# A change to a kernel

A Trainium2 kernel in Tile. Each change is traced through the code before it is run; then its result is given, and at the end why.

## The inputs

The reference program's inputs, by name, type and shape:

~~~text
L0_attn_x: float32 [2, 1024, 128]
L0_attn_ln_scale: float32 [128]
L0_attn_ln_bias: float32 [128]
L0_attn_wq: float32 [128, 128]
L0_attn_wk: float32 [128, 128]
L0_attn_wv: float32 [128, 128]
L0_ffn_gate_W: float32 [128, 8]
L0_ffn_W1: float32 [8, 128, 64]
L0_ffn_b1: float32 [8, 64]
L0_ffn_W2: float32 [8, 64, 128]
L0_ffn_b2: float32 [8, 128]
L0_ffn_Ws1: float32 [128, 64]
L0_ffn_bs1: float32 [64]
L0_ffn_Ws2: float32 [64, 128]
L0_ffn_bs2: float32 [128]
L0_ffn_route_scale: float32 []
L1_attn_Wq: float32 [128, 1024]
L1_attn_Wk: float32 [128, 512]
L1_attn_Wv: float32 [128, 512]
L1_attn_Wo: float32 [1024, 128]
L1_ffn_scale: float32 [128]
L1_ffn_gate_w: float32 [16, 128]
L1_ffn_gate_b: float32 [16]
L1_ffn_mlp1_w: float32 [16, 256, 128]
L1_ffn_mlp1_b: float32 [16, 256]
L1_ffn_mlp2_w: float32 [16, 128, 128]
L1_ffn_mlp2_b: float32 [16, 128]
~~~

## The kernel

This version passes the check below. Parts that the changes do not touch are left out, as marked.

~~~python
import math
from collections import Counter, defaultdict
from itertools import islice
from contextlib import ExitStack, contextmanager
import concourse.bass as bass
import concourse.tile as tile
from concourse import mybir
from concourse.masks import make_identity
F32 = mybir.dt.float32
F32R = mybir.dt.float32r
I32 = mybir.dt.int32
AF = mybir.ActivationFunctionType
ALU = mybir.AluOpType
AX = mybir.AxisListType
PE = mybir.EngineType.PE
PSUM = bass.MemoryType.PSUM
DRAM = bass.MemoryType.DRAM
D = 128
B = 2
T = 1024
NCHUNK = 4
CH = 512
TPC = 4
ORDER = """
# ... lines 25 to 28 left out
APART = (3, 7, 14, 15, 22, 23, 26, 27, 30, 31)
INV_SQRT_D = 1.0 / float(D) ** 0.5
def cols(t, w=128):
    return slice(t * w, (t + 1) * w)
def run(*gens):
    for g in gens:
        for _ in g:
            pass
class Side:
    def __init__(self, net=None):
        self.q = []
        self.net = net
    def add(self, gen):
        self.q.append(gen)
    def step(self, n=1):
        while n > 0 and self.q:
            with ExitStack() as ctx:
                if self.net is not None:
                    for ins in self.net.marks.values():
                        ctx.enter_context(self.net.tc.issue_after(ins.ins))
                if next(self.q[0], self) is self:
                    self.q.pop(0)
                else:
                    n -= 1
    def drain(self):
        while self.q:
            self.step()
class Net:
    def __init__(self, tc, aps):
        self.tc = tc
        self.nc = tc.nc
        self.a = aps
    def pool(self, ctx, name, bufs=1, space=None, side=None):
        kw = {} if space is None else {"space": space}
        if space is not DRAM:
            kw["reuse_waits"] = "tile"
        if side is not None:
            kw["side"] = side
        return ctx.enter_context(self.tc.tile_pool(name=name, bufs=bufs, **kw))
    def setup(self, ctx):
# ... lines 69 to 76 left out
        self.tok = self.pool(ctx, "tok", 2)
        self.hl = self.pool(ctx, "hl", 1)
        self.dram = self.pool(ctx, "dram", 2, DRAM)
        self.pst = self.pool(ctx, "pst", 3, PSUM)
        self.psy = self.pool(ctx, "psy", 1, PSUM)
        self.x = [self.const.tile([128, TPC, D], F32, name=f"x_{c}") for c in range(NCHUNK)]
        xin = self.a["x"].rearrange("(c t p) d -> c p t d", p=128, t=TPC)
# ... lines 84 to 86 left out
        self.ident = self.const.tile([128, 128], F32, name="ident")
        make_identity(nc, self.ident)
        ones = self.tok.tile([128, CH], F32, tag="xT", name="ones")
        nc.vector.memset(ones, 1.0)
        self.zero = self.const.tile([128, 1], F32, name="zero")
        nc.vector.memset(self.zero, 0.0)
        self.ones_r = self.const.tile([128, 128], F32R, name="ones_r")
        nc.vector.tensor_copy(self.ones_r, ones[:, 0:128])
        self.ones = ones
    def pt(self, shape, name):
        return self.pst.tile(shape, F32, tag="t", name=name)
    def rsqrt(self, v, n, name):
        nc = self.nc
        y = self.small.tile([128, n], F32, tag="rsy", name=f"rs_{name}")
        w = self.small.tile([128, n], F32, tag="rsw", name=f"rw_{name}", bufs=1)
        nc.vector.tensor_single_scalar(w.bitcast(I32), v.bitcast(I32), 1, ALU.logical_shift_right)
        nc.vector.tensor_scalar(y.bitcast(I32), w.bitcast(I32), -1.0, float(0x5F3759DF), ALU.mult, ALU.add)
        for _ in range(3):
            nc.vector.tensor_mul(w, y, y)
            nc.vector.scalar_tensor_tensor(w, w, -0.5, v, ALU.mult, ALU.mult)
            nc.vector.scalar_tensor_tensor(y, w, 1.5, y, ALU.add, ALU.mult)
        return y
    def stats(self, srcs, name):
        nc = self.nc
        n = len(srcs)
        st = self.small.tile([128, n, nc.vector.BN_STATS_DIM], F32, tag="bnst", name=f"bs_{name}", bufs=1)
        mv = self.small.tile([128, n, 2], F32, tag="bnmv", name=f"mv_{name}", bufs=2)
        for i, src in enumerate(srcs):
            nc.vector.bn_stats(st[:, i, :], src)
            nc.vector.bn_aggr(mv[:, i, :], st[:, i, :])
            if i % 2 == 1:
                yield
        return mv
    def layer_norm(self, dsts, srcs, name, mul=1.0, eps=1e-5):
        nc = self.nc
        n = len(srcs)
        mv = yield from self.stats(srcs, name)
        v = self.small.tile([128, n], F32, tag="rsv", name=f"rv_{name}")
# ... lines 125 to 133 left out
    def split(self, dst, src, lo=None):
        nc = self.nc
        k = nc.scalar.copy(dst[0], src)
        self.low_part = (lo or nc.vector).tensor_sub(dst[1], src, dst[0].bitcast(F32))
        return k
    def mm3(self, out, lhs, rhs, start=True, stop=True):
        for i, (l, r) in enumerate(((0, 0), (0, 1), (1, 0))):
            self.nc.tensor.matmul(out, lhsT=lhs[l], rhs=rhs[r], start=start and i == 0, stop=stop and i == 2)
    def transposes(self, dst, src):
        for t in range(TPC):
            self.nc.tensor.transpose(dst[:, cols(t)], src[:, t, :], self.ident)
    def attn0(self, ctx, cb, side_plan):
        nc, a = self.nc, self.a
        NG = 4
        wp = self.pool(ctx, "a0w")
        self.hot_r = wp.tile([128, CH], F32R, name="hot_r")
# ... lines 150 to 154 left out
        def weight(name):
            return [wp.tile([128, 128], F32, name=name)] + [
                wp.tile([128, 128], F32R, name=f"{name}{i}") for i in range(2)
            ]
        wq, wk_, wq0, wk0 = (weight(x) for x in ("wq", "wk", "wq0s", "wk0s"))
        wv = wp.tile([128, 128], F32, name="wv")
        lnT = wp.tile([128, 2], F32, name="lnT")
        hm = wp.tile([128, 5], F32, name="hmask")
        mexp = [wp.tile([128, TPC, 128], F32R, name=f"mexp{i}") for i in range(2)]
        id_r = [wp.tile([128, 128], F32R, name=f"id_r{i}") for i in range(2)]
        lnsb = wp.tile([128, 2, D], F32, name="lnsb")
# ... lines 166 to 178 left out
        KS = [big[b].tile([128, NG, T], F32R, name=f"KS_{b}") for b in range(B)]
        V = [[big[b].tile([128, 4, 16, 32], F32, name=f"V_{b}_{i}") for i in range(2)] for b in range(B)]
        scratch = {}
        for k, c in [(0, 0), (1, 0), (1, 1), (0, 1), (1, 2), (1, 3), (0, 2), (0, 3)]:
            scratch[c, k] = self.dram.tile([NG, 4, 32, CH], F32, tag="a0d", name=f"{'qk'[k]}d_{c}", bufs=8)
        def ones_rows(cks):
            for c, k in cks:
                nc.sync.dma_start(out=scratch[c, k][:, :, 24:32, :], in_=self.hot_r.bitcast(F32))
            yield
# ... lines 188 to 192 left out
        def constants():
            with behind("lo"):
                for b in range(B):
                    for i in range(2):
                        nc.gpsimd.memset(V[b][i][:, :, :, 8:9], 1.0)
                nc.gpsimd.tensor_copy(id_r[0], self.ident)
                nc.gpsimd.tensor_scalar_mul(id_r[1], self.ident, hm[:, 4:5])
            for x in mexp:
                nc.scalar.copy(x.rearrange("p t r -> p (t r)"), zero.to_broadcast([128, CH]))
            yield
        xns, xTs = {}, {}
        after = {}
        def behind(name):
            return self.tc.issue_after(after[name].ins)
        def ln_stats(cs):
            n = TPC * len(cs)
            st = self.small.tile([128, n, nc.vector.BN_STATS_DIM], F32, tag="bnst", name=f"bs_a0_{cs[0]}", bufs=1)
            mv = self.small.tile([128, n, 2], F32, tag="bnmv", name=f"mv_a0_{cs[0]}", bufs=2)
            for i, c in enumerate(cs):
                for t in range(TPC):
                    k = i * TPC + t
                    nc.vector.bn_stats(st[:, k, :], self.x[c][:, t, :])
                    nc.vector.bn_aggr(mv[:, k, :], st[:, k, :])
                yield mv
        def ln_scale(cs, mv):
            n = TPC * len(cs)
            v = self.small.tile([128, n], F32, tag="rsv", name=f"rv_a0_{cs[0]}")
            nc.vector.tensor_scalar(v, mv[:, :, 1], 1.000001, 1e-11, ALU.mult, ALU.add)
            rs = self.rsqrt(v, n, f"a0_{cs[0]}")
            nm = self.small.tile([128, n], F32, tag="rsn", name=f"rn_a0_{cs[0]}", bufs=2)
            after["nm"] = nc.vector.scalar_tensor_tensor(nm, mv[:, :, 0], -1.0, rs, ALU.mult, ALU.mult)
            for i, c in enumerate(cs):
                lnp[c] = (mv, rs, nm, i * TPC)
        lnp = {}
        def prep_xn(c, act=range(TPC)):
            mv, rs, nm, k = lnp[c]
            xn = xns[c] = self.tok.tile([128, TPC, D], F32, tag="xn", name=f"xn0_{c}")
            for t in range(TPC):
                src = self.x[c][:, t, :]
                j = slice(k + t, k + t + 1)
                if t in act:
                    self.marks["L"] = nc.scalar.activation(
                        xn[:, t, :], src, AF.Identity, bias=nm[:, j], scale=rs[:, j]
                    )
                else:
                    after["xn"] = nc.vector.tensor_scalar(xn[:, t, :], src, mv[:, k + t, 0:1], rs[:, j], ALU.subtract, ALU.mult)
            yield
        def prep_x0(c):
            tp = self.pt([128, CH], f"tp0_{c}")
            self.transposes(tp, xns[c])
            xT = self.tok.tile([128, CH], F32, tag="xT", name=f"xT0_{c}")
            xh = [self.hl.tile([128, CH], F32R, tag=f"fh{k}", name=f"xT{k}_{c}", bufs=3) for k in range(2)]
            self.marks["L"] = nc.scalar.activation(xh[0], tp, AF.Identity, bias=lnT[:, 1:2], scale=lnT[:, 0:1])
            nc.vector.tensor_scalar(xT, tp, lnT[:, 0:1], lnT[:, 1:2], ALU.mult, ALU.add)
            after["x"] = nc.vector.tensor_sub(xh[1], xT, xh[0].bitcast(F32))
            xTs[c] = (xT, xh)
            yield
        def prep_x(c, lo=None):
            tp = self.pt([128, CH], f"tp0_{c}")
            self.transposes(tp, xns[c])
            xT = self.tok.tile([128, CH], F32, tag="xT", name=f"xT0_{c}")
            self.marks["L"] = nc.scalar.activation(xT, tp, AF.Identity, bias=lnT[:, 1:2], scale=lnT[:, 0:1])
            yield
            xh = [self.hl.tile([128, CH], F32R, tag=f"fh{k}", name=f"xT{k}_{c}", bufs=3) for k in range(2)]
            self.marks["L"] = self.split(xh, xT, lo)
            after["lo"] = self.low_part
            xTs[c] = (xT, xh)
            yield
        def prep_q(c):
            p = self.pt([128, CH], f"pq_{c}")
            self.mm3(p, wq[1:], xTs[c][1])
            hl = [wk.tile([128, CH], F32R, tag=f"hl{k}", name=f"q{k}_{c}", bufs=4 - k) for k in range(2)]
            self.marks["L"] = self.split(hl, p)
            store(hl, (0, 0, 1), c, 0)
            if c == 0:
                loads.append((self.u0, lambda: qload(c)))
            yield
        def qload(c):
            if c > 0:
                QM[c] = wk.tile([128, NG, CH], F32R, tag="QM", name=f"QM_{c}")
            bands(QM[c], scratch[c, 0], 0 if c else 1)
        def banded(dst, w, c, k):
            p = self.pt([128, CH], f"pb{k}_{c}")
            for l, r in ((0, 0), (1, 0)):
                nc.tensor.matmul(p, lhsT=w[1 + l], rhs=xTs[c][1][r], start=l == 0, stop=False)
            return lambda: banded_low(p, dst, w, c, k)
        def banded_low(p, dst, w, c, k):
            nc.tensor.matmul(p, lhsT=w[1], rhs=xTs[c][1][1], start=False, stop=True)
            t = wk.tile([128, CH], F32R, tag="bt", name=f"bt{k}_{c}")
            self.marks["L"] = nc.scalar.activation(t, p, AF.Identity, bias=hm[:, 2 * k + 1 : 2 * k + 2], scale=hm[:, 2 * k : 2 * k + 1])
            after["b"] = nc.vector.tensor_sub(dst, p, t.bitcast(F32))
        def store(hl, order, c, k):
            d = scratch[c, k]
            for i, w in enumerate(order):
                self.marks["D"] = nc.sync.dma_start(out=d[:, :, 8 * i : 8 * i + 8, :], in_=hl[w].bitcast(F32))
            return d
        def bands(dst, d, g0):
            nc.sync.dma_start(out=dst[:, g0:].bitcast(F32), in_=d[g0:].rearrange("g j r t -> (j r) g t"))
        def prep_k(c):
            p = self.pt([128, CH], f"pk_{c}")
            self.mm3(p, wk_[1:], xTs[c][1])
            hl = [wk.tile([128, CH], F32R, tag=f"hl{k}", name=f"k{k}_{c}", bufs=4 - k) for k in range(2)]
            self.marks["L"] = self.split(hl, p)
            d = store(hl, (0, 1, 0), c, 1)
            (loads if c < 2 else late).append(
                (self.u0, lambda: bands(KS[c // 2][:, :, cols(c % 2, CH)], d, 1 if c < 2 else 0))
            )
            yield
        loads, late = [], []
        def prep_v(c):
            xT = xTs[c][0]
            p = self.pt([128, CH], f"pv_{c}")
            for t in range(TPC):
                nc.tensor.matmul(p[:, cols(t)], lhsT=xT[:, cols(t)], rhs=wv, start=True, stop=True)
            self.marks["L"] = nc.scalar.copy(
                V[c // 2][c % 2][:, :, :, 0:8], p.rearrange("p (t h d) -> p t h d", t=4, h=16)
            )
            yield
        def prep_res(c):
            xn = xns[c]
            with ExitStack() as ctx:
                ctx.enter_context(behind("lo"))
                nc.gpsimd.tensor_mul(xn, xn, lnsb[:, 0:1, :].to_broadcast([128, TPC, D]))
                nc.gpsimd.tensor_add(xn, xn, lnsb[:, 1:2, :].to_broadcast([128, TPC, D]))
                nc.gpsimd.tensor_add(self.x[c], self.x[c], xn)
            yield
        def prep_b(c, w, k, dst):
            banded(dst, w, c, k)()
            yield
        def weights0():
            with self.tc.issue_after(self.marks["D"].ins):
                self.ffn0_weights()
            yield
        QM = {}
        mxs = {}
        sts = []
        QX = {}
        def s_unit(n, t, h, pr):
            c, g = groups[n]
            if n not in mxs:
                mxs[n] = self.small.tile([128, 2, 4, TPC], F32, tag="mx", name=f"mx_{n}", bufs=3)
            ps = ps_s.tile([128, 2, CH], F32, tag="s", name=f"s_{n}_{t}_{h}_{pr}")
            for k in range(2):
                r = slice(32 * (2 * pr + k), 32 * (2 * pr + k) + 24)
                with ExitStack() as ctx:
                    if len(sts) > 5:
                        ctx.enter_context(self.tc.issue_after(sts[-5].ins))
                    self.last_s = nc.tensor.matmul(
                        ps[:, k, :], lhsT=QM[c][r, g, cols(t)], rhs=KS[c // 2][r, g, cols(h, CH)], start=True, stop=True
                    )
                if k == 0:
                    yield
            with behind("nm"):
                self.marks["V"] = nc.vector.tensor_reduce(
                    mxs[n][:, h, 2 * pr : 2 * pr + 2, t : t + 1], ps, AX.X, ALU.max, negate=True
                )
        def dense(ps, k):
            for _ in range(k):
                nc.tensor.matmul(ps, lhsT=self.ones_r, rhs=self.hot_r, start=True, stop=True)
        def s_finish(n):
            m = mxs.pop(n)
            x = mexp[n % 2]
            nc.vector.tensor_tensor(
                x.rearrange("p t (j r) -> p j t r", j=4)[:, :, :, 24], m[:, 0], m[:, 1], ALU.min
            )
            def row():
                c, g = groups[n]
                ps = self.pt([128, CH], f"qx_{n}")
                nc.tensor.matmul(ps, lhsT=id_r[1], rhs=QM[c][:, g, :], start=True, stop=False)
                for t in range(TPC):
                    nc.tensor.matmul(ps[:, cols(t)], lhsT=x[:, t, :], rhs=id_r[0], start=False, stop=t == 3)
                QX[n] = wk.tile([128, CH], F32R, tag="QX", name=f"QX_{n}", bufs=3)
                nc.scalar.copy(QX[n], ps)
            due[now[0] + 4].append(row)
        pairs = [None, None]
        sts.clear()
        def st_unit(n, kt, j, wide=False):
            c, g = groups[n]
            if j % 2 == 0:
                pairs[0] = ptp.tile([128, 2, CH], F32, tag="pt", name=f"pt_{n}_{kt}_{j}")
                pairs[1] = ps_s.tile([128, 2, CH], F32, tag="s", name=f"stw_{n}_{kt}_{j}") if wide else None
            e = pairs[0][:, j % 2, :]
            w = pairs[1]
            ps = self.pt([128, CH], f"st_{n}_{kt}_{j}") if w is None else w[:, j % 2, :]
            sts.append(
                nc.tensor.matmul(
                    ps, lhsT=KS[c // 2][32 * j : 32 * j + 25, g, cols(kt)], rhs=QX[n][32 * j : 32 * j + 25, :],
                    start=True, stop=True,
                )
            )
            if w is None:
                self.marks["A"] = nc.scalar.activation(e, ps, AF.Exp, scale=INV_SQRT_D)
            elif j % 2 == 1:
                self.marks["A"] = nc.scalar.activation(pairs[0], w, AF.Exp, scale=INV_SQRT_D)
            return e
        avs = {}
        def av_half(n, kt, i, es):
            c, g = groups[n]
            if (kt, i) == (0, 0):
                avs[n] = self.psy.tile([128, CH], F32, tag="y", name=f"av_{n}")
            q = cols(i, 256)
            def av(j):
                return nc.tensor.matmul(
                    avs[n][cols(j, 32), q], lhsT=V[c // 2][kt // 4][:, kt % 4, 4 * g + j, :], rhs=es[j][:, q],
                    start=kt == 0 and i == 0, stop=kt == 7 and i == 1, tile_position=(0, 32 * j),
                )
            if (kt, i) == (0, 0) and n % 4 == 0:
                dense(avs[n], BURST)
            first = av(3)
            with self.tc.issue_after(first.ins):
                for j in (2, 1, 0):
                    av(j)
        def av_finish(n):
            o = wk.tile([128, CH], F32, tag="avs", name=f"avs_{n}", bufs=1)
            nc.scalar.copy(o, avs.pop(n))
            due[now[0] + 5].append(lambda: av_add(n, o))
        def av_add(n, o):
            c, g = groups[n]
            tp = self.pt([128, CH], f"avt_{n}")
            for t in range(TPC):
                nc.tensor.transpose(tp[:, cols(t)], o[:, cols(t)], self.ident)
            tv = tp.rearrange("p (m e) -> p m e", e=32)
            rz = self.small.tile([128, 16], F32, tag="rz", name=f"rz_{n}")
            nc.vector.reciprocal(rz, tv[:, :, 8])
            ov = self.small.tile([128, 16, 8], F32, tag="ov", name=f"ov_{n}", bufs=1)
            nc.vector.tensor_mul(ov, tv[:, :, 0:8], rz.unsqueeze(2).to_broadcast([128, 16, 8]))
            self.nx[("a0", c)] += 1
            xs = self.x[c][:, :, cols(g, 32)]
            nc.gpsimd.tensor_add(xs, xs, ov.rearrange("p (t h) e -> p t (h e)", t=4))
        groups = [(c, g) for c in range(NCHUNK) for g in range(NG)]
        s_stream = [(n, t, h, pr) for n in range(16) for t in range(TPC) for h in range(2) for pr in range(2)]
        s_stream[:16] = [(0, t, h, pr) for h in range(2) for t in range(TPC) for pr in range(2)]
        t_stream = [(n, kt, j) for n in range(16) for kt in range(8) for j in range(4)]
        LEAD = 19
        BURST = 5
        AVLAG = 4
        hot = self.psy.tile([128, CH], F32, tag="y", name="hot")
        manual = self.tc.manual_schedule(engines={PE})
        manual.__enter__()
        dense(hot, 20)
        for mv in ln_stats((0,)):
            ln_scale((0,), mv)
        run(prep_xn(0, (1, 3)))
        st123 = ln_stats((1, 2, 3))
        with behind("xn"):
            next(st123)
        run(prep_x0(0))
        with behind("x"):
            next(st123)
            mv = next(st123)
        with self.tc.issue_after(self.marks["L"].ins):
            for w in (wk_, wq):
                self.split(w[1:], w[0], nc.gpsimd)
        dense(hot, 4)
        QM[0] = wk.tile([128, NG, CH], F32R, tag="QM", name="QM_0")
        low = [
            banded(QM[0][:, 0, :], wq0, 0, 0),
            banded(KS[0][:, 0, cols(0, CH)], wk0, 0, 1),
        ]
        for f in low:
            f()
        dense(hot, 8)
        with behind("b"), self.tc.issue_after(self.marks["L"].ins):
            ln_scale((1, 2, 3), mv)
            run(prep_xn(1))
        x1, x2, x3 = (prep_x(c, nc.gpsimd) for c in (1, 2, 3))
        lead = {
            0: (1, prep_k(0)),
            1: (2, prep_q(0)),
            2: (2, x1),
            3: (1, x1, prep_v(0), constants(), prep_res(0), prep_res(1)),
            4: (4,),
            5: (1, prep_b(1, wk0, 1, KS[0][:, 0, cols(1, CH)])),
            6: (1, prep_k(1), prep_xn(2)),
            7: (1, prep_v(1)),
            8: (1, prep_q(1)),
            9: (4, x2),
            10: (2, x2, prep_xn(3)),
            11: (1, prep_k(2)),
            12: (1, prep_q(2)),
            13: (2, x3),
            14: (2, x3, prep_res(2), prep_res(3)),
            15: (1, prep_k(3)),
            16: (1, prep_q(3)),
            17: (1, prep_v(2)),
            18: (1, prep_v(3)),
        }
        side = Side(self)
        def warm(k):
            with self.tc.issue_after(self.last_s.ins):
                dense(hot, k)
        def s_gen():
            for n, t, h, pr in s_stream:
                yield from s_unit(n, t, h, pr)
                if (t, h, pr) == (3, 1, 1):
                    s_finish(n)
                yield
        sg = s_gen()
        now = [0]
        due = defaultdict(list)
        def tick():
            for f in due.pop(now[0], ()):
                f()
            now[0] += 1
        at = defaultdict(list)
        for n in range(16):
            for i in range(16):
                at[32 * n + 3 + AVLAG + (2 * i + 2 if i < 8 else 2 * i)].append((n, i // 2, i % 2))
        with manual_end(manual):
            for u in range(2 * LEAD):
                next(sg)
                self.u0 = u
                if u % 2 == 1:
                    k, *gens = lead[u // 2]
                    for g in gens:
                        side.add(islice(g, 1))
                        side.drain()
                    warm(k)
                while loads and loads[0][0] + 3 <= u:
                    with self.tc.issue_after(self.marks["D"].ins):
                        loads.pop(0)[1]()
                tick()
            while loads:
                loads.pop(0)[1]()
            es = {}
            over = False
            plan = {24: weights0, **side_plan}
            u = 0
            while at or due:
                if u in (8, 136, 264):
                    qload(u // 128 + 1)
                if u in (40, 60):
                    late.pop(0)[1]()
                if u in plan:
                    side.add(plan[u]())
                if over:
                    if u % 2 == 0:
                        side.step(2 if u % 4 == 0 else 1)
                elif u % (4 if u < 160 else 10 if u < 300 else 6) == 2 and side.q:
                    side.step()
                if u == 160:
                    assert not side.q
                if u < 9 and u % 2 == 0:
                    warm(2)
                if u < len(t_stream):
                    es[t_stream[u]] = st_unit(*t_stream[u], over)
                over = next(sg, True) is True
                for n, kt, i in at.pop(u, ()):
                    av_half(n, kt, i, [es[n, kt, j] for j in range(4)])
                    if (kt, i) == (7, 1):
                        due[now[0] + 1].append(lambda n=n: av_finish(n))
                        if n == 7:
                            cb.close()
                tick()
                u += 1
            side.drain()
    def topk(self, sc, k, E, name):
        nc = self.nc
        n = sc.shape[1]
        idx = self.idx[:, 0:E].unsqueeze(1).to_broadcast([128, n, E])
        s1 = self.small.tile([128, n, 1], F32, tag="tk1", name=f"tk1_{name}")
        eq = self.small.tile([128, n, E], F32, tag="tk2", name=f"tk2_{name}", bufs=2)
        work = self.small.tile([128, n, E], F32, tag="tk3", name=f"tk3_{name}", bufs=2)
        sel = self.small.tile([128, n, E], F32, tag="tk4", name=f"tk4_{name}", bufs=2)
        first = self.small.tile([128, n, 1], F32, tag="tk5", name=f"tk5_{name}")
        for i in range(k):
            cur = sc if i == 0 else work
            m = first if i == 0 else s1
            nc.vector.tensor_reduce(m, cur, AX.X, ALU.max)
            nc.vector.tensor_tensor(eq, cur, m.to_broadcast([128, n, E]), ALU.is_equal)
            nc.vector.tensor_mul(eq, eq, idx)
            nc.vector.tensor_reduce(s1, eq, AX.X, ALU.max)
            nc.vector.tensor_tensor(eq, eq, s1.to_broadcast([128, n, E]), ALU.is_equal)
            if i + 1 < k:
                nc.vector.scalar_tensor_tensor(work, eq, -3.0e38, cur, ALU.mult, ALU.add)
            if i == 0:
                nc.vector.tensor_copy(sel, eq)
            else:
                nc.vector.tensor_add(sel, sel, eq)
            yield
        return sel, first
    def normalise(self, w, E, name):
        nc = self.nc
        n = w.shape[1]
        s = self.small.tile([128, n, 1], F32, tag="nrm", name=f"nrm_{name}")
        nc.vector.tensor_reduce(s, w[:, :, 0:E], AX.X, ALU.add)
        nc.vector.reciprocal(s, s)
        nc.vector.tensor_mul(w[:, :, 0:E], w[:, :, 0:E], s.to_broadcast([128, n, E]))
    def ffn0_weights(self):
        nc, a = self.nc, self.a
        wp = self.f0wp
        ld = nc.sync.dma_start
        self.f0gw = wp.tile([128, 8], F32, name="f0gw")
        self.f0w1 = [wp.tile([128, 576], F32, name="f0w1")] + [wp.tile([128, 576], F32R, name=f"f0w1{i}") for i in range(2)]
        self.f0b1 = wp.tile([128, 5], F32, name="f0b1")
        self.f0w2 = wp.tile([128, 5, 128], F32, name="f0w2")
        self.f0rs = wp.tile([128, 1], F32, name="f0rs")
        self.idx = self.const.tile([128, 16], F32, name="idx")
        ld(out=self.f0w1[0], in_=a["f0w1"])
        ld(out=self.f0gw, in_=a["f0gw"])
        ld(out=self.f0b1, in_=a["f0b1"])
        ld(out=self.f0w2, in_=a["f0w2"])
        ld(out=self.f0rs, in_=a["f0rs"].to_broadcast([128, 1]))
        ld(out=self.idx, in_=a["idx"].to_broadcast([128, 16]))
        self.split(self.f0w1[1:], self.f0w1[0], nc.gpsimd)
        self.f0st = {}
    def ffn0_front(self, *cs):
        nc = self.nc
        E = 8
        n = TPC * len(cs)
        name = f"f0_{cs[0]}"
        assert all(self.nx[("a0", c)] == 4 for c in cs)
        xls = [self.tok.tile([128, TPC, D], F32, tag="xn", name=f"f0xl_{c}") for c in cs]
        yield from self.layer_norm(
            [xl[:, t, :] for xl in xls for t in range(TPC)], [self.x[c][:, t, :] for c in cs for t in range(TPC)], name
        )
        def pt(shape, name):
            if self.psu is not None:
                return self.psu.tile(shape, F32, tag="v", name=name, bufs=1)
            return self.pt(shape, name)
        xTs, xhs = [], []
        for c, xl in zip(cs, xls):
            tp = pt([128, CH], f"f0tp_{c}")
            self.transposes(tp, xl)
            xT = self.tok.tile([128, CH], F32, tag="xT", name=f"f0T_{c}")
            nc.scalar.copy(xT, tp)
            xTs.append(xT)
            yield
        for c, xT in zip(cs, xTs):
            xh = [self.hl.tile([128, CH], F32R, tag=f"fh{k}", name=f"f0x{k}_{c}", bufs=3) for k in range(2)]
            self.split(xh, xT)
            xhs.append(xh)
            yield
        lg = pt([128, n, E], f"f0lg_{cs[0]}")
        for i, xT in enumerate(xTs):
            for t in range(TPC):
                nc.tensor.matmul(lg[:, TPC * i + t, :], lhsT=xT[:, cols(t)], rhs=self.f0gw, start=True, stop=True)
        sc = self.small.tile([128, n, E], F32, tag="f0sc", name=f"sc_{name}", bufs=2)
        nc.scalar.activation(sc, lg, AF.Exp, scale=-1.0)
        yield
        nc.vector.tensor_scalar(sc, sc, 1.0, None, ALU.add)
        nc.vector.reciprocal(sc, sc)
        nc.vector.tensor_scalar(sc, sc, self.f0rs, None, ALU.mult)
        yield
        sel, _ = yield from self.topk(sc, 2, E, name)
        g = self.small.tile([128, n, E + 1], F32, tag="f0g", name=f"g_{name}", bufs=2)
        nc.vector.memset(g[:, :, E : E + 1], 1.0)
        nc.vector.tensor_mul(g[:, :, 0:E], sc, sel)
        self.normalise(g, E, name)
        yield
        for i, c in enumerate(cs):
            gp = pt([E + 1, CH], f"f0gp_{c}")
            self.transposes(gp, g[:, TPC * i : TPC * i + TPC, :])
            gT = self.hl.tile([128, CH], F32, tag="fgT", name=f"f0gT_{c}", bufs=3)
            nc.scalar.copy(gT[64 : 65 + E], gp)
            gd = self.dram.tile([E, CH], F32, tag="f0gd", name=f"f0gd_{c}", bufs=4)
            nc.sync.dma_start(out=gd, in_=gT[64 : 64 + E])
            self.f0st[c] = (xhs[i], gT, gd)
            yield
    def ffn0_up(self, c):
        nc, wk = self.nc, self.f0k
        xh, gT, gd = self.f0st[c]
        gb = [wk.tile([128, CH], F32, tag="f0gb", name=f"f0gb_{c}_{f}", bufs=4) for f in range(4)]
        for e in range(8):
            nc.sync.dma_start(
                out=gb[e // 2][cols(e % 2, 64), :], in_=gd[e : e + 1, :].to_broadcast([64, CH])
            )
        hs = []
        for f in (4, 0, 1, 2, 3):
            m = 128 if f < 4 else 64
            if self.psu is None:
                p = self.pt([128, CH], f"f0p_{c}_{f}")
            else:
                p = self.psu.tile([128, CH], F32, tag="u", name=f"f0p_{c}_{f}", bufs=3)
            self.mm3(p[:m], [w[:, 128 * f : 128 * f + m] for w in self.f0w1[1:]], xh)
            h = gT if f == 4 else wk.tile([128, CH], F32, tag="f0h", name=f"f0h_{c}_{f}", bufs=6)
            nc.scalar.activation(h[:m], p[:m], AF.Gelu, bias=self.f0b1[:m, f : f + 1])
            if f < 4:
                (nc.gpsimd if f in (0, 2) else nc.vector).tensor_mul(h, h, gb[f])
            hs.append((h, m if f < 4 else 73, f))
            if self.early:
                yield
        self.f0st[c] = hs
        yield
    def ffn0_down(self, c):
        nc = self.nc
        hs = self.f0st.pop(c)
        whole = self.early
        if whole:
            y = self.psy.tile([128, TPC, D], F32, tag="y", name=f"f0y_{c}")
        for t in range(TPC):
            yt = y[:, t, :] if whole else self.pt([128, D], f"f0y_{c}_{t}")
            for h, m, f in hs:
                nc.tensor.matmul(yt, lhsT=h[:m, cols(t)], rhs=self.f0w2[:m, f, :], start=f == 4, stop=f == 3)
            if not whole:
                xt = self.x[c][:, t, :]
                nc.vector.tensor_add(xt, xt, yt)
                self.nx[("f0", c)] += 1
            yield
        if whole:
            nc.vector.tensor_add(self.x[c], self.x[c], y)
            self.nx[("f0", c)] += 4
        yield
    def attn1_weights(self, ctx):
        nc, a = self.nc, self.a
        wp = self.pool(ctx, "a1w", side="right")
        ld = nc.sync.dma_start
        self.cos = wp.tile([128, T], F32, name="cos")
        self.sin = wp.tile([128, T], F32, name="sin")
        self.cmask = wp.tile([128, CH], F32, name="cmask")
        self.bmask = wp.tile([4, 4, 1], F32, name="bmask")
        self.a1wq = [wp.tile([128, 1024], F32R, name=f"a1wq{i}") for i in range(2)]
        self.a1wk = [wp.tile([128, 512], F32R, name=f"a1wk{i}") for i in range(2)]
        self.a1wvo = [wp.tile([128, 4, 256], F32R, name=f"a1wvo{i}") for i in range(2)]
        for ws, nm, i in ((self.a1wk, "a1wk", 0), (self.a1wq, "a1wq", 0), (self.a1wq, "a1wq", 1)):
            raw = self.tok.tile([128, CH], F32, tag="xT", name=f"r_{nm}{i}")
            ld(out=raw, in_=a[nm][:, cols(i, CH)])
            yield
            self.split([w[:, cols(i, CH)] for w in ws], raw, nc.gpsimd)
            yield
        for kv in range(4):
            raw = self.tok.tile([128, CH], F32, tag="xT", name=f"r_wvo{kv}")
            ld(out=raw[:, 0:128], in_=a["a1wvT"][:, kv, :])
            ld(out=raw[:, 128:384].rearrange("p (h d) -> p h d", h=2), in_=a["a1wo"][:, 2 * kv : 2 * kv + 2, :])
            yield
            p = self.pt([128, 256], f"wvo_{kv}")
            nc.tensor.matmul(p, lhsT=raw[:, 0:128], rhs=raw[:, 128:384], start=True, stop=True)
            self.split([w[:, kv, :] for w in self.a1wvo], p)
            yield
        ld(out=self.cos, in_=a["cos"])
        ld(out=self.sin, in_=a["sin"])
        ld(out=self.cmask, in_=a["cmask"])
        ld(out=self.bmask, in_=a["bmask"])
        yield
    def attn1_pools(self, ctx):
        self.a1x = self.pool(ctx, "a1x", 1, side="right")
        self.a1p = self.pool(ctx, "a1p", 2, side="right")
        self.a1r = self.pool(ctx, "a1r", 2, side="right")
        self.a1k = self.pool(ctx, "a1wkp", 2, side="right")
        rp = self.pool(ctx, "a1rows", side="right")
        self.rows = [rp.tile([128, 4, 128], F32R, name=f"rows_{i}") for i in range(3)]
        self.four_r = rp.tile([128, 128], F32R, name="four_r")
        for r in self.rows:
            self.nc.gpsimd.memset(r.bitcast(F32), 0.0)
        self.nc.gpsimd.memset(self.four_r.bitcast(F32), 0.0)
        self.nc.gpsimd.tensor_copy(self.four_r[0:4], self.ones_r[0:4].bitcast(F32))
    def attn1_x(self, b):
        return [self.a1x.tile([128, 2, CH], F32R, tag=f"a1xT{k}", name=f"a1xT{k}_{b}") for k in range(2)]
    def attn1_front(self, b, xh, i):
# ... lines 742 to 744 left out
        xl = self.tok.tile([128, TPC, D], F32, tag="xn", name=f"a1xl_{c}")
# ... lines 746 to 753 left out
    def rope(self, dst, p, i, name):
        nc, wk = self.nc, self.a1r
        cs = cols(i, CH)
        A = wk.tile([128, CH], F32, tag="rA", name=f"rA_{name}", bufs=2)
        Bt = wk.tile([128, CH], F32, tag="rB", name=f"rB_{name}")
        nc.vector.tensor_mul(A, p, self.cos[:, cs])
        nc.vector.tensor_mul(Bt[0:64], p[64:128], self.sin[64:128, cs])
        nc.vector.tensor_mul(Bt[64:128], p[0:64], self.sin[0:64, cs])
        nc.gpsimd.tensor_add(A, A, Bt)
        nc.scalar.copy(dst[0], A)
        nc.gpsimd.tensor_sub(dst[1], A, dst[0].bitcast(F32))
    def attn1_proj(self, b, kv, xh):
        nc, pp = self.nc, self.a1p
        K = [pp.tile([128, T], F32R, tag=f"K{k}", name=f"K{k}_{b}_{kv}") for k in range(2)]
        Q = [pp.tile([128, 2, T], F32R, tag=f"Q{k}", name=f"Q{k}_{b}_{kv}") for k in range(2)]
        V = pp.tile([128, 8, 2, 129], F32, tag="V", name=f"V_{b}_{kv}")
# ... lines 770 to 794 left out
    def rows_apart(self, b, kv, qc):
        return 16 * b + 4 * kv + qc in APART
    def attn1_s(self, kvt, b, kv, qc, res):
        nc, wk = self.nc, self.a1k
        K, Q, V = kvt
        m = self.small.tile([128, 4], F32, tag="a1m", name=f"m_{b}_{kv}_{qc}")
        for t in range(2):
            qt = 2 * qc + t
            n = (qt + 1) * 128
            for h in range(2):
                col = m[:, 2 * h + t : 2 * h + t + 1]
                ini = -3.0e38
                for k0 in range(0, n, CH):
                    k1 = min(n, k0 + CH)
                    s = self.a1s.tile([128, CH], F32, tag="s", name=f"s_{b}_{kv}_{h}_{qt}_{k0}")
                    with ExitStack() as ctx:
                        if len(self.sts1) > 4:
                            ctx.enter_context(self.tc.issue_after(self.sts1[-4].ins))
                        nc.tensor.matmul(
                            s[:, 0 : k1 - k0], lhsT=Q[0][:, h, cols(qt)], rhs=K[0][:, k0:k1], start=True, stop=True
                        )
                    if k1 < n:
                        ini = self.small.tile([128, 1], F32, tag="pm", name=f"pm_{b}_{kv}_{h}_{qt}_{k0}")
# ... lines 818 to 826 left out
        if self.rows_apart(b, kv, qc):
            mb = wk.tile([128, 4, 128], F32, tag="mb", name=f"mb_{b}_{kv}_{qc}")
            nc.scalar.copy(mb[0:4, 0, :], tp)
            md = self.dram.tile([4, 128], F32, tag="a1md", name=f"md_{b}_{kv}_{qc}", bufs=4)
# ... lines 831 to 834 left out
            return
        r = self.rows[self.nx["rows"] % len(self.rows)]
        self.nx["rows"] += 1
        nc.vector.tensor_mul(r[0:4], self.bmask.to_broadcast([4, 4, 128]), tp.unsqueeze(1).to_broadcast([4, 4, 128]))
        res[(b, kv, qc)] = r
        yield
    def attn1_st(self, kvt, b, kv, qc, kt, mr):
        nc, wk = self.nc, self.a1k
        K, Q, V = kvt
        last = kt == 2 * qc + 1
        w = 128 if last else 256
        q0 = 2 * qc * 128 + 256 - w
        p = self.pt([128, 2, 256], f"st_{b}_{kv}_{qc}_{kt}")
        o = p[:, :, 256 - w :]
        apart = self.rows_apart(b, kv, qc)
        for i, (l, r) in enumerate(((0, 0), (0, 1), (1, 0))):
            k = nc.tensor.matmul(
                o, lhsT=K[l][:, cols(kt)], rhs=Q[r][:, :, q0 : q0 + w], start=i == 0, stop=apart and i == 2
            )
        self.sts1.append(k)
        self.marks["E"] = k
        mv = mr.rearrange("p (h t) q -> p h (t q)", h=2)[:, :, 256 - w :]
        if not apart:
            nc.tensor.matmul(o, lhsT=self.four_r, rhs=mv, start=False, stop=True)
        e = wk.tile([128, 2, 256], F32, tag="pt", name=f"pt_{b}_{kv}_{qc}_{kt}", bufs=4)
# ... lines 860 to 863 left out
        self.marks["A"] = k
        if kt >= 2 * qc:
            d = e[:, :, cols(kt - 2 * qc)]
            nc.gpsimd.affine_select(d, d, [[0, 2], [1, 128]], ALU.is_ge, 0.0, base=0, channel_multiplier=-1)
        return e
    def attn1_av(self, kvt, b, kv, qc, kt, e, acc):
        nc = self.nc
        V = kvt[2]
        for t in range(2):
            qt = 2 * qc + t
            if kt > qt:
                continue
            if kt == 0:
                if t == 0:
                    o = self.a1o.tile([128, CH], F32, tag="o", name=f"o_{b}_{kv}_{qt}")
                else:
                    o = self.psy.tile([128, CH], F32, tag="y", name=f"o_{b}_{kv}_{qt}")
                acc[t] = o[:, 0:258].rearrange("p (h d) -> p h d", h=2)
            for h in range(2):
                nc.tensor.matmul(
                    acc[t][:, h, :], lhsT=e[:, h, cols(t)], rhs=V[:, kt, h, :],
                    start=(kt == 0 and h == 0), stop=(kt == qt and h == 1),
                )
            if kt == qt:
                self.nx[("a1", 2 * b + qt // 4)] += 1
                rz = self.small.tile([128, 2, 1], F32, tag="a1rz", name=f"rz_{b}_{kv}_{qt}")
                nc.vector.reciprocal(rz, acc[t][:, :, 128:129])
                xt = self.x[2 * b + qt // 4][:, qt % 4, :]
                w = self.a1k.tile([128, 2, 128], F32, tag="fin", name=f"w_{b}_{kv}_{qt}", bufs=1)
# ... lines 893 to 896 left out
    def attn1(self, first, first_gen, xh, side_plan):
# ... lines 898 to 918 left out
        def s_stream():
            for b, kv, qc in units:
                need = 5 if qc < 2 else 10
                while pdone.get((b, kv), 0) < need:
                    next(ps)
                yield from self.attn1_s(kvts[(b, kv)], b, kv, qc, mres)
# ... lines 925 to 930 left out
        for u, (b, kv, qc) in enumerate(units):
            for g in side_plan.get(u, ()):
                extra.add(g())
            kvt = kvts[(b, kv)]
            while (b, kv, qc) not in mres:
                next(ss)
                lead += 1
            mr = mres.pop((b, kv, qc))
            acc = {}
            for kt in range(2 * qc + 2):
                e = self.attn1_st(kvt, b, kv, qc, kt, mr)
                step += 1
                while lead < 13 + step * 28 // 20:
# ... lines 944 to 950 left out
                extra.step()
                lag.append((kvt, b, kv, qc, kt, e, acc))
                if len(lag) > 1:
                    self.attn1_av(*lag.pop(0))
        for args in lag:
            self.attn1_av(*args)
        extra.drain()
    def ffn1_weights(self):
        nc, a = self.nc, self.a
        wp = self.f1wp
        E = 16
        ld = nc.sync.dma_start
        self.f1w1 = [wp.tile([128, E, 128], F32R, name=f"f1w1{i}") for i in range(2)]
        self.f1w2 = [wp.tile([128, E, 128], F32R, name=f"f1w2{i}") for i in range(2)]
        self.f1gw = wp.tile([128, E], F32, name="f1gw")
        self.f1gb = wp.tile([128, E], F32, name="f1gb")
        self.f1b1 = wp.tile([128, E], F32, name="f1b1")
        self.f1b2 = wp.tile([E, 128], F32, name="f1b2")
        self.f1sc = wp.tile([128, 1], F32, name="f1sc")
# ... lines 970 to 974 left out
        for nm, ws in (("f1w1", self.f1w1), ("f1w2", self.f1w2)):
            for q in range(4):
                raw = self.tok.tile([128, CH], F32, tag="xT", name=f"{nm}r{q}").rearrange("p (e i) -> p e i", e=4)
# ... lines 978 to 987 left out
    def ffn1_front(self, c):
        nc = self.nc
        E = 16
# ... lines 991 to 993 left out
        v = self.small.tile([128, 2 * TPC], F32, tag="f1v", name=f"f1v_{c}")
# ... lines 995 to 998 left out
        xl = self.tok.tile([128, TPC, D], F32, tag="xl", name=f"f1xl_{c}")
        tt = self.tok.tile([128, TPC, D], F32, tag="xn", name=f"f1tt_{c}")
# ... lines 1001 to 1009 left out
        xT = self.tok.tile([128, CH], F32, tag="xT", name=f"f1T_{c}")
        nc.scalar.mul(xT, tp, self.f1sc)
        yield
        xh = [self.hl.tile([128, CH], F32R, tag=f"fh{k}", name=f"f1x{k}_{c}", bufs=3) for k in range(2)]
# ... lines 1014 to 1018 left out
        g = self.small.tile([128, TPC, E], F32, tag="f1g", name=f"f1g_{c}", bufs=2)
# ... lines 1020 to 1033 left out
        gT = self.hl.tile([E, CH], F32, tag="fgT", name=f"f1gT_{c}", bufs=3)
        nc.scalar.copy(gT, gp)
        gd = self.dram.tile([E, CH], F32, tag="f1gd", name=f"f1gd_{c}", bufs=4)
# ... lines 1037 to 1039 left out
    def ffn1_back(self, c, wk, pu, out):
        nc = self.nc
        E = 16
        LAG = 7
# ... lines 1044 to 1046 left out
        def bcast(e):
            gb = wk.tile([128, CH], F32, tag="f1gb", name=f"f1gb_{c}_{e}", bufs=8)
            nc.sync.dma_start(out=gb, in_=gd[e : e + 1, :].to_broadcast([128, CH]))
            gbs.append(gb)
        for e in range(4):
            bcast(e)
        y = self.psy.tile([128, CH], F32, tag="y", name=f"f1y_{c}")
        nc.tensor.matmul(y, lhsT=self.f1b2, rhs=gT, start=True, stop=False)
        hs = []
        for e in range(E + LAG):
            if e + 4 < E:
                bcast(e + 4)
            if e < E:
                p = pu.tile([128, CH], F32, tag="u", name=f"f1p_{c}_{e}")
                self.mm3(p, [w[:, e, :] for w in self.f1w1], xh)
                f = wk.tile([128, CH], F32, tag="f", name=f"f1f_{c}_{e}", bufs=5)
# ... lines 1063 to 1066 left out
            if 0 <= d < E:
                fs = [wk.tile([128, CH], F32R, tag=f"fs{k}", name=f"f1s{k}_{c}_{d}", bufs=8) for k in range(2)]
                self.split(fs, hs[d], nc.gpsimd if d % 5 in (1, 3) and d < (E if c < 3 else 10) else nc.vector)
                hs[d] = fs
            d = e - LAG
# ... lines 1072 to 1074 left out
        yT = wk.tile([128, CH], F32, tag="f1yT", name=f"f1yT_{c}")
# ... lines 1076 to 1080 left out
        res = self.tok.tile([128, TPC, D], F32, tag="xl", name=f"res_{c}")
# ... lines 1082 to 1085 left out
def manual_end(manual):
    try:
        yield
    finally:
        manual.__exit__(None, None, None)
def interleave(main, *sides, ratio=1):
    s = Side()
    for g in sides:
        s.add(g)
    for _ in main:
        s.step(ratio)
    s.drain()
def held(net, gen):
    while True:
        with ExitStack() as ctx:
            for ins in net.marks.values():
                ctx.enter_context(net.tc.issue_after(ins.ins))
            if next(gen, gen) is gen:
                return
        yield
def later(gen, n):
    for _ in range(n):
        yield
    yield from gen
# ... lines 1110 to 1112 left out
    def dump():
        for c in range(NCHUNK):
            tc.nc.sync.dma_start(out=out[c], in_=n.x[c])
# ... lines 1116 to 1155 left out
                def front1():
                    xh[1] = n.attn1_x(1)
                    yield from n.attn1_front(1, xh[1], 0)
                    yield from n.attn1_front(1, xh[1], 1)
                def weights1():
                    cr.close()
                    n.f1wp = n.pool(c2, "f1w")
                    yield from n.ffn1_weights()
# ... lines 1164 to 1225 left out
def kernel(**inputs):
# ... lines 1227 to 1232 left out
    for k, v in arrays.items():
        aps[k] = nc.dram_tensor(f"in_{k}", v.shape, mybir.dt.from_np(v.dtype), kind="ExternalInput").ap()
    aps["out"] = nc.dram_tensor("out_0", (B * T, D), F32, kind="ExternalOutput").ap()
# ... lines 1236 to 1240 left out
~~~

## The check

Each version is built for the chip and then run in the instruction-level simulator with its race detector on. The run must end, and the outputs must be finite and agree with the reference within bounds. A version can fail by a data race, a semaphore race, a deadlock, NaN or inf, wrong values, a read of memory that it has not written, or a refusal by the build. The simulator fills memory that was never written with NaN and refuses most reads of bytes that still belong to an earlier tile. Tile gives a tile its slot at its first write; tiles of one tag take their slots in the order in which the code first writes them, while other ready work may be reordered; a deadlock over slots is found when the kernel is built. The race detector takes semaphore waits and drains, with what follows from them, as order. Queue order serves between TensorE's matmuls and transposes, except in the row-tile case below; on another engine it does not order a compute instruction's write after an earlier compute instruction's read, whatever the distance. It also counts as data races, when nothing orders them, two engines on one PSUM bank and 32-partition quadrant, reads included; two matmuls from different row tiles of one tiling mode into one bank and quadrant; and two Pool instructions in which different Q7 cores both read or both write the same 16 partitions, the cores being counted from each operand's start partition. A wait on an engine's compute instruction covers its earlier compute instructions. Most reads of SBUF or PSUM bytes last written under another tensor's name are refused, padding included.

## Change 1, to the kernel above

~~~diff
--- before.py
+++ after.py
@@ -388,7 +388,7 @@
         avs = {}
         def av_half(n, kt, i, es):
             c, g = groups[n]
-            if (kt, i) == (0, 0):
+            if n not in avs:
                 avs[n] = self.psy.tile([128, CH], F32, tag="y", name=f"av_{n}")
             q = cols(i, 256)
             def av(j):
@@ -396,7 +396,7 @@
                     avs[n][cols(j, 32), q], lhsT=V[c // 2][kt // 4][:, kt % 4, 4 * g + j, :], rhs=es[j][:, q],
                     start=kt == 0 and i == 0, stop=kt == 7 and i == 1, tile_position=(0, 32 * j),
                 )
-            if (kt, i) == (0, 0) and n % 4 == 0:
+            if (kt, i) == (0, 0) and n % 8 == 0:
                 dense(avs[n], BURST)
             first = av(3)
             with self.tc.issue_after(first.ins):
@@ -537,6 +537,9 @@
                 if u < len(t_stream):
                     es[t_stream[u]] = st_unit(*t_stream[u], over)
                 over = next(sg, True) is True
+                if u % 32 == 7 and 7 < u < len(t_stream):
+                    avs[u // 32] = self.psy.tile([128, CH], F32, tag="y", name=f"av_{u // 32}")
+                    dense(avs[u // 32], 1)
                 for n, kt, i in at.pop(u, ()):
                     av_half(n, kt, i, [es[n, kt, j] for j in range(4)])
                     if (kt, i) == (7, 1):
~~~

### Trace

1. Hunks in diff order.
 - Hunk 1: the guard that creates `avs[n]` changes from `(kt, i) == (0, 0)` to `n not in avs`. It touches the `psy` pool, tag "y", bufs=1, one PSUM bank.
 - Hunk 2: `dense(avs[n], BURST)` runs for `n % 8 == 0`, so groups 4 and 12 lose five matmuls.
 - Hunk 3: at `u % 32 == 7 and 7 < u < len(t_stream)` the main loop creates `avs[u // 32]` and writes it with one `dense` matmul (`ones_r`, `hot_r`, start and stop True), before `at.pop(u, ())`.

2. Schedule of the halves. `at[32 * n + 3 + AVLAG + ...]` with AVLAG 4 gives i=0 at 32n+9, i=7 and i=8 both at 32n+23, and i=15 at 32n+37. Group 0 runs u=9..37, group 1 u=41..69, group 15 u=489..517. The hook fires at u=39, 71, ..., 487, so `u // 32` is 1, 2, ..., 15. `len(t_stream)` is 16·8·4 = 512, so 519 is excluded, and 7 is excluded by `7 < u`. Each of groups 1..15 gets exactly one early tile, two units before its first half.

3. Is the previous "y" tile finished in code order by then? At u=37, half (7,1) of group 0 does `due[now[0] + 1].append(... av_finish(n))`. The tick at u=37 pops the current entry and advances; the tick at u=38 runs `nc.scalar.copy(o, avs.pop(n))`. The new write is traced at u=39. A middle trip: group 7 ends at 261, its copy is at 262, and the hook at 263 makes av_8. The last: group 14 ends at 485, copy 486, hook 487. The single slot has had its last reader traced before the next first write each time, by one unit.

4. Can the wait for that slot close a cycle? TensorE order is manual, so dense at u=39 blocks later matmuls until ScalarE's copy of av_0 is done. That copy needs the av matmuls through u=37, which are earlier on TensorE. It also needs the slot of `avs_{n}` (tag "avs", bufs=1), whose last readers are the transposes in `av_add`. For the previous group those run at `due[now[0] + 5]`, i.e. u=32n+11, far earlier. Exps of later units cannot be needed by the copy. No edge leads back to the dense matmul; its cost is a possible stall only.

5. Does another user of tag "y" sit between u=32n+7 and 32n+9? `ffn0_down` takes `self.psy.tile` when `self.early`, and it yields after each t, adding only after four of them. The side steps at most two items in that window (u=32n+8, two when `over`, one otherwise). A y tile opened there would already be unreleased at the first half of the passing version, and one opened earlier would overlap the previous av tile. The assignment of `early` and `side_plan` is in left-out lines, but such a placement cannot fit the old three-unit gap either. `hot` is last written before the main loop. After 487 no new early tile is made, so the tail drain is as before.

6. Guard of hunk 1. For n=0 at u=9, `avs` is empty, so the tile is created. For n≥1 the key exists from the hook until `avs.pop(n)`, and the last half precedes the pop. No second tile of one name arises, and no half meets a missing key.

7. Does the dense data (128 partitions × 512 columns, has_written bits set) leak into the sum? The first half has `start=kt == 0 and i == 0` for all four j, columns 0..255, in quadrants 32j. The Trainium skill's PSUM page says first_mm clears the bits over the whole 2 KiB bank for the quadrants written, without clearing data. At (0,1), start is False on columns 256..511: bits are clear, so the dense values are overwritten. Then kt=1..7 accumulate. All four quadrants are cleared before any i=1 matmul, which comes two units later. Group 8 gets one dense at 263 and five more at 265, all before its start.

8. Bank conflicts. Dense uses K=128 from partition 0; av uses K=128 with `tile_position=(0, 32 * j)`, so these differ in columns but never in row tile. TensorE queue order serves. The ScalarE read of the old tile against the dense write is two engines on one bank; Tile's reuse wait at the new tile's first write orders it, and that write is the dense itself, ahead of every av matmul in manual order.

9. Operands of the new matmul: 128×128 F32R stationary, 128×512 F32R moving, 512 fp32 outputs, exactly one bank. `ones_r` is written in `setup`. `hot_r` belongs to `wp` and is already read by `dense(hot, 20)`; its fill is in the omitted lines, and `warm(k)` keeps using it. `cb.close()` at u=261 comes before the hook at 263, yet `dense` names neither big K nor V; `wp` is opened on `ctx`, so `hot_r` stays.

10. Dropping the burst for groups 4 and 12 removes no initialisation: their `start` halves define every column as in step 7, and their slot wait now sits on the hook's dense.

11. Weighing: no fault is found. The riskiest access is the dense write into av_{n+1} one unit after the copy of av_n. It is closed by `due[now[0] + 1]`, which puts the copy at u=32(n+1)+6 before the hook at +7, and by the start flags that discard the dense values. The forecast is a pass, with small doubt from the unseen side plan.

Verdict before the run: it passes the check (chance of passing: 92 in 100).

### Result

The version passed the check. It also gave the right result on a Trainium2 chip.

## Why change 1 passed

A near version deadlocked:

~~~text
DeadlockException: Deadlock detected!
Tile QM_2_1749 (needed by I-1750, InstDMACopy from kernel.py::290) is waiting for a slot of tag 'QM' of pool 'a0wk' (bufs=2); all of that tag's slots are held by QM_0_275, QM_1_676.
Tile r_a1wq1_3200 (needed by I-3201, InstDMACopy from kernel.py::710) is waiting for a slot of tag 'xT' of pool 'tok' (bufs=2); all of that tag's slots are held by r_a1wk0_2898, r_a1wq0_3066.
Tile av_0_674 (needed by I-675, InstMatmult from kernel.py::351) is waiting for a slot of tag 'y' of pool 'psy' (bufs=1); all of that tag's slots are held by hot_175.
If the tiles on a line above must be live at the same time, raise bufs= for their tag or give some of them another tag.
[cut]
~~~

From that version to this one:

~~~diff
--- before.py
+++ after.py
@@ -389,4 +389,6 @@
         def av_half(n, kt, i, es):
             c, g = groups[n]
+            if n not in avs:
+                avs[n] = self.psy.tile([128, CH], F32, tag="y", name=f"av_{n}")
             q = cols(i, 256)
             def av(j):
@@ -536,5 +538,5 @@
                     es[t_stream[u]] = st_unit(*t_stream[u], over)
                 over = next(sg, True) is True
-                if u % 32 == 7 and u < len(t_stream):
+                if u % 32 == 7 and 7 < u < len(t_stream):
                     avs[u // 32] = self.psy.tile([128, CH], F32, tag="y", name=f"av_{u // 32}")
                     dense(avs[u // 32], 1)
~~~

The easiest place to break is the single slot of tag "y" around group 0. `hot` holds it, and `hot` is still in use inside the main loop: `if u < 9 and u % 2 == 0: warm(2)` calls `dense(hot, k)` at u = 0, 2, 4, 6 and 8. A first write of `av_0` before u=8 would need a slot that frees only after that last write. Since TensorE is scheduled in manual order, the last write stands behind it.

The near version did this. Its hook fired at u=7, and the message says `av_0_674`, needed by the matmul I-675, waits for 'y' while `hot_175` holds it. That I-675 is the hook's `dense` is likely: `QM_1_676`, taken by `qload` at u=8, has the next number. The stuck QM and xT slots are likely consequences.

Here `7 < u` drops that firing, and `if n not in avs` creates `av_0` in the first half at u=9, after the warm at u=8. For groups 1 to 15 the copy is traced at u=32n+6 and the hook at 32n+7, so each previous holder's last reader precedes the new first write. `start=kt == 0 and i == 0` then clears the bits, so the dense values are discarded. The rule is the given one that a tile gets its slot at its first write; the message names the pair.

The trace in hindsight. The forecast was right. Steps 2, 3 and 7 decide groups 1 to 15, and their numbers recount correctly. Step 5 is false in "`hot` is last written before the main loop": `warm(2)` writes `hot` at u = 0, 2, 4, 6 and 8 of that loop. The trace noted that 7 is excluded by `7 < u` but never asked why, so the near version's deadlock stayed unseen, and step 11 named another access as the riskiest. Step 5 also rested on the unprinted `early` and `side_plan` for `ffn0_down`, and step 9 on the left-out fill of `hot_r`; the pass settles both for this version.

To carry over. When a tile's first write moves earlier on a bufs=1 tag under manual TensorE order, list every remaining write and read of the slot's present holder, including calls inside helpers such as `warm`, and check that all of them are issued before the new first write.
